# A change to a kernel

A Trainium2 kernel in raw Bass. Each change is traced through the code before it is run; then its result is given, and at the end why.

## The inputs

From the reference program:

~~~python
kernel_name = 'mk_prb_d2_jaxref_r8_587b2d'
~~~

The reference program's inputs, by name, type and shape:

~~~text
L0_attn_query: float32 [4, 1024, 128]
L0_attn_key: float32 [4, 256, 128]
L0_attn_value: float32 [4, 256, 128]
L0_attn_in_proj_weight: float32 [384, 128]
L0_attn_out_proj_weight: float32 [128, 128]
L0_ffn_w_gate: float32 [352, 128]
L0_ffn_w_up: float32 [352, 128]
L0_ffn_w_down: float32 [128, 352]
L1_attn_Wq: float32 [128, 128]
L1_attn_Wk: float32 [128, 128]
L1_attn_Wv: float32 [128, 128]
L1_attn_Wo: float32 [128, 128]
L1_attn_bo: float32 [128]
L1_attn_Wconv: float32 [128, 128, 3]
L1_ffn_gate_w: float32 [128, 8]
L1_ffn_bias: float32 [8]
L1_ffn_up_w: float32 [8, 128, 512]
L1_ffn_up_b: float32 [8, 512]
L1_ffn_down_w: float32 [8, 512, 128]
L1_ffn_down_b: float32 [8, 128]
L1_ffn_sw_up: float32 [128, 512]
L1_ffn_sb_up: float32 [512]
L1_ffn_sw_down: float32 [512, 128]
L1_ffn_sb_down: float32 [128]
~~~

## The kernel

This version passes the check below. Parts that the changes do not touch are left out, as marked.

~~~python
from contextlib import ExitStack
import concourse.bass as bass
from concourse import mybir
ALU = mybir.AluOpType
ACT = mybir.ActivationFunctionType
F32 = mybir.dt.float32
BF16 = mybir.dt.bfloat16
F32R = mybir.dt.float32r
I32 = mybir.dt.int32
U32 = mybir.dt.uint32
AX = mybir.AxisListType
P = 128
B, T, E = 4, 1024, 128
H, D = 16, 8
TILES = B * T // P
CHUNK = 512
CHUNKS = B * T // CHUNK
CT = CHUNK // P
INNER = 352
FPB = 16
STRIDE = 3
KEYS1 = 1 + (T - STRIDE) // STRIDE + 1
EXPERTS, HID = 8, 512
HT = HID // P
GH = 4
GROUPS = H // GH
PARTS = 3
# ... lines 28 to 30 left out
EPS = 1e-5
# ... lines 32 to 35 left out
START = 1
COLUMN_US, LOAD_US, PASS_US, LANE_US, REDUCE_US, EXP_US, EXP_COLUMN_US, TAIL_US, STORE_US, LOADED_US = (
# ... lines 38 to 40 left out
BANKS = 3
BANK_USES = ("fill", "turn_max", "turn_out")
COUNTS = {
    "project": """
        xn_ready xq_steps xn_turned xnt_copied q_projected k_projected v_projected xq_turned xqt_copied
        heads_done rests_done middles_done tails_done v_copied
        q_stored0 q_stored1 k_stored0 k_stored1""",
    "ffn": """
        operand_cleared gate_up_done silu_done hidden_steps magic_done hq_ready hq_turned hqt_copied down_done y_added""",
    "attention": """
# ... lines 51 to 60 stand in the diff
        cut_done cut_stored0 cut_stored1 x_head x_tail x_turned up_done gelu_done heads_act heads_dve tails_done
        down_done sums_read y_turned rows_done pairs_added totals_added bias_added o_turned ot_copied projected
        x_added res_steps res_ready""",
}
TOPK = 2
SLOT_TILES = (B * T * TOPK - EXPERTS) // CHUNK + EXPERTS
SLOTS = SLOT_TILES * CHUNK
ROW = E + 2
# ... lines 69 to 72 left out
BATCH_CUTS = CUTS // (B - 1)
# ... lines 74 to 77 left out
def prime(eng, semaphores):
    for semaphore in semaphores.values():
        eng.sem_inc(semaphore, START)
def wait_apart(eng, semaphore, value, passed):
    eng.wait_ge(semaphore, value)
    eng.sem_inc(passed, 1)
def fp4_scales(eng, x, amax, scale, inverse, step, base, scale_free=None):
    eng.tensor_reduce(amax, x, AX.X, ALU.max, apply_absolute_value=True).then_inc(step, 1)
    eng.wait_ge(step, base + 1)
    if scale_free is not None:
        eng.wait_ge(*scale_free)
    eng.tensor_scalar(scale, amax, 1.0 / 6.0, 1e-12, ALU.mult, ALU.max).then_inc(step, 1)
# ... lines 90 to 107 left out
def moments(dve, stats, mean, var, tmp, step, base):
    n_half = P // 2
    dve.tensor_tensor(mean, stats[:, :, 1], stats[:, :, 4], ALU.add).then_inc(step, 1)
    dve.tensor_tensor(tmp, stats[:, :, 1], stats[:, :, 4], ALU.subtract).then_inc(step, 1)
    dve.tensor_tensor(var, stats[:, :, 2], stats[:, :, 5], ALU.add).then_inc(step, 1)
    dve.wait_ge(step, base + 3)
    dve.tensor_scalar(mean, mean, 0.5, None, ALU.mult).then_inc(step, 1)
    dve.scalar_tensor_tensor(tmp, tmp, 0.25, tmp, ALU.mult, ALU.mult).then_inc(step, 1)
    dve.wait_ge(step, base + 5)
    dve.scalar_tensor_tensor(var, var, 1.0 / (2 * n_half), tmp, ALU.mult, ALU.add).then_inc(step, 1)
def split_parts(pool, x, rest, parts, step, base, passed):
    pool.tensor_scalar(parts[:, 0, :], x, 1.0, 0.0, ALU.mult, ALU.add).then_inc(step, 1)
    pool.wait_ge(step, base + 1)
    pool.tensor_tensor(rest, x, parts[:, 0, :], ALU.subtract).then_inc(step, 1)
    wait_apart(pool, step, base + 2, passed)
    pool.tensor_scalar(parts[:, 1, :], rest, 1.0, 0.0, ALU.mult, ALU.add).then_inc(step, 1)
    pool.wait_ge(step, base + 3)
    pool.tensor_tensor(parts[:, 2, :], rest, parts[:, 1, :], ALU.subtract).then_inc(step, 1)
ROW_PARTS = ((0, 3), (3, 2), (5, 1))
Q_ORDER, K_ORDER = range(PARTS), range(PARTS - 1, -1, -1)
LOADS = 4 * len(ROW_PARTS)
STORES = 16 * PARTS
def store_parts(sp, where, order, parts, first, count, stored):
    for row, part in enumerate(order):
        dst = where[:, row, :, :, bass.ds(first, count)].rearrange("g d a t -> g (d a) t")
        sp.dma_start(dst, parts[:, part, :]).then_inc(stored, 16)
def load_operands(sp, sb, dram, layer, keys, b, g):
    loaded = sb["loaded"][g]
    for odd in range(2):
        r0 = PROWS * odd
        for product, n in ROW_PARTS:
            rows = slice(r0 + product * D, r0 + (product + n) * D)
            src = dram[f"q{layer}"][2 * g + odd, 0:n, :, :, bass.ds(b * T, T)].rearrange("n d a t -> (n d) a t")
            sp.dma_start(sb["qp"][g][rows, odd:GH:2, 0:T], src).then_inc(loaded, 16)
            src = dram[f"k{layer}"][2 * g + odd, PARTS - n:PARTS, :, :, bass.ds(b * keys, keys)].rearrange("n d a t -> (n d) a t")
            sp.dma_start(sb["kp"][g][rows, :, 0:keys], src).then_inc(loaded, 16)
# ... lines 144 to 150 left out
    for i, (where, rows, stored) in enumerate((("q0", Q_ORDER, "q_stored"), ("k0", K_ORDER, "k_stored"))):
# ... lines 152 to 154 left out
def first_projection(nc, io, sb, dram):
    with ExitStack() as ctx:
        def tmp(name, shape, dt=F32):
            return ctx.enter_context(nc.sbuf_tensor(name, shape, dt))
        def sem(name):
            return ctx.enter_context(nc.semaphore(name))
        def bank(name):
            return ctx.enter_context(nc.psum_tensor(name, [P, 512], F32))
# ... lines 163 to 165 left out
        stats, var, mtmp = tmp("n_stats", [P, TILES, 6]), tmp("n_var", [P, TILES]), tmp("n_tmp", [P, TILES])
        NB = CHUNK // FPB
        xn = [tmp(f"n_xn{i}", [P, CHUNK]) for i in range(2)]
        xv, xm, xq = (tmp(n, [P, CHUNK]) for n in ("n_v", "n_m", "n_xq"))
        am, sc, inv = (tmp(n, [P, NB]) for n in ("n_am", "n_sc", "n_inv"))
        xnt = tmp("n_xnt", [P, CHUNK])
        parts = qk_parts(sb)
        p_xn, p_xq, p_v, p_w = bank("n_pxn"), bank("n_pxq"), bank("n_pv"), bank("n_pw")
        p_qk = [[bank(f"n_p{name}{par}") for name in "qk"] for par in range(2)]
        w_zero, w_in, x_in, qkv_in = sem("w_zero"), sem("w_in"), [sem(f"x_in{b}") for b in range(B)], sem("qkv_in")
        stats_done, moment_steps, root_steps = sem("stats_done"), sem("moment_steps"), sem("root_steps")
# ... lines 177 to 182 left out
        BT = T // P
        s = sb["counts"]["project"]
        blocks = lambda a: a[:, :].rearrange("p (a b) -> p a b", b=FPB)
        X = sb["x"]
        block = ctx.enter_context(nc.Block())
        @block.sync
        def _(sp):
            x_view = io["x"].rearrange("b (g p) e -> p (b g) e", p=P)
            for b in range(B):
                tiles = slice(b * T // P, (b + 1) * T // P)
# ... lines 193 to 206 left out
        def _(pool):
            def root(b):
                tiles = slice(b * BT, (b + 1) * BT)
                pool.wait_ge(moment_steps, 6 * (b + 1))
                pool.tensor_scalar(var[:, tiles], var[:, tiles], 1.0, EPS, ALU.mult, ALU.add).then_inc(root_steps, 1)
                pool.wait_ge(root_steps, 2 * b + 1)
                pool.tensor_tensor(sb["rstd"][:, tiles], var[:, tiles], sb["minus_half"][:, tiles], ALU.pow)\
                    .then_inc(root_steps, 1)
# ... lines 215 to 261 left out
        def _(dve):
            def statistics(b):
                tiles = slice(b * BT, (b + 1) * BT)
# ... lines 265 to 268 left out
                moments(dve, stats[:, tiles, :], sb["mean"][:, tiles], var[:, tiles], mtmp[:, tiles], moment_steps, 6 * b)
            def normalise(n):
                if n % (BT // CT) == 0:
                    dve.wait_ge(root_steps, 2 * (n * CT // BT + 1))
                    dve.wait_ge(moment_steps, 6 * (n * CT // BT + 1))
                if n >= 2:
                    dve.wait_ge(s["xn_turned"], n - 1)
                for t in range(CT):
                    g = n * CT + t
                    dve.tensor_scalar(xn[n % 2][:, t * P:(t + 1) * P], X[:, g, :], sb["mean"][:, g:g + 1],
                                      sb["rstd"][:, g:g + 1], ALU.subtract, ALU.mult).then_inc(s["xn_ready"], 1)
# ... lines 280 to 306 left out
            def turn_xn(n):
                pe.wait_ge(s["xn_ready"], (n + 1) * CT)
                if n:
                    pe.wait_ge(s["xnt_copied"], n)
                for t in range(CT):
                    last = pe.transpose(p_xn[:, t * P:(t + 1) * P], xn[n % 2][:, t * P:(t + 1) * P], sb["ident"][:, :])
                last.then_inc(s["xn_turned"], 1)
# ... lines 314 to 320 left out
            def project(n):
                pe.wait_ge(s["xnt_copied"], n + 1)
                if n >= 2:
                    pe.wait_ge(s["tails_done"], 2 * (n - 1))
                for i, done in enumerate(("q_projected", "k_projected")):
                    pe.matmul(p_qk[n % 2][i][:, :], sb["wqkv"][:, i * E:(i + 1) * E], xnt[:, :],
                              start=True, stop=True, skip_group_check=True).then_inc(s[done], 1)
# ... lines 328 to 373 left out
            def copy_xn(n):
                act.wait_ge(s["xn_turned"], n + 1)
                if n:
                    act.wait_ge(s["v_projected"], n)
                act.activation(xnt[:, :], p_xn[:, :], ACT.Copy).then_inc(s["xnt_copied"], 1)
# ... lines 379 to 427 left out
def quantised_ffn(nc, sb, dram):
    with ExitStack() as ctx:
        def tmp(name, shape, dt=F32):
            return ctx.enter_context(nc.sbuf_tensor(name, shape, dt))
        def bank(name):
            return ctx.enter_context(nc.psum_tensor(name, [P, 512], F32))
# ... lines 434 to 543 left out
            def add(i):
                act.wait_ge(s["down_done"], START + i + 1)
                act.activation(sb["x"][:, 2 * i:2 * i + 2, :].rearrange("p a e -> p (a e)"), p_down[i % 2][:, 0:2 * P],
                               ACT.Copy).then_inc(s["y_added"], 1)
# ... lines 548 to 591 left out
class Geometry:
    def __init__(self, layer):
        self.layer = layer
        self.keys = T if layer == 0 else KEYS1
        self.key_tiles = -(-self.keys // P)
        self.fills, self.steps = [], []
# ... lines 598 to 611 left out
        for c in range(T // CHUNK):
            last_key = (c + 1) * CHUNK - 1 if layer == 0 else ((c + 1) * CHUNK - 1) // STRIDE
            reach = P if layer == 0 else P * STRIDE
            for kt in range(last_key // P + 1):
# ... lines 616 to 619 left out
                self.steps.append(dict(c=c, kt=kt, rows=min(P, self.keys - kt * P), off=off, mask=mask,
                                       first=kt == 0, last=kt == last_key // P))
        self.F, self.S = len(self.fills), len(self.steps)
        self.masked = [n for n, st in enumerate(self.steps) if st["mask"]]
        self.split = 5 if layer == 0 else 4
    def order(self):
        S, F, units = self.S, self.F, B * GROUPS
# ... lines 627 to 636 left out
        order, pe, dve, act, pool, use = [], 0, 0, 0, 0, 0
# ... lines 638 to 640 left out
        turns, outs, emptied, sums_free, before = [], [], [], 0, None
        while sums < units * S or outs:
            n, k, half = pairs // (2 * S), pairs // 2 % S, pairs % 2
            at = n + steps_share[k]
            bank = max(pe, banks[use % BANKS] + PASS_US)
# ... lines 646 to 662 left out
            if what in BANK_USES:
                mine, use = use % BANKS, use + 1
# ... lines 665 to 712 left out
def counted_before(layer):
    geo = Geometry(0)
# ... lines 715 to 721 left out
def attention(nc, io, sb, dram, layer):
    geo = Geometry(layer)
    F, S, M = geo.F, geo.S, len(geo.masked)
    v_all = sb[f"v{layer}"]
    mask_s = [sb["mask_s0"][:, :]] if layer == 0 else [sb["mask_s1"][:, r, :] for r in range(STRIDE)]
    with ExitStack() as ctx:
        def tmp(name, shape, dt=F32):
            return ctx.enter_context(nc.sbuf_tensor(f"a{layer}_{name}", shape, dt))
        def sem(name):
            return ctx.enter_context(nc.semaphore(f"a{layer}_{name}"))
# ... lines 732 to 761 left out
        def cut(pool, b, i):
            at = BATCH_CUTS * b + i
            wait_apart(pool, sb["raw_in"][i % 2], 16 * (BATCH_CUTS // 2 * b + i // 2 + 1), sb["passed"])
            wait_apart(pool, e[f"cut_stored{i % 2}"], START + 16 * (BATCH_CUTS // 2 * b + i // 2), sb["passed"])
            pool.tensor_scalar(parts[i % 2][:, 0, :], raw[i % 2][:, :], 1.0, 0.0, ALU.mult, ALU.add)\
                .then_inc(e["cut_done"], 1)
            pool.wait_ge(e["cut_done"], START + 2 * at + 1)
            pool.tensor_tensor(parts[i % 2][:, 1, :], raw[i % 2][:, :], parts[i % 2][:, 0, :].bitcast(F32), ALU.subtract)\
                .then_inc(e["cut_done"], 1)
        @block.sync
        def _(sp):
# ... lines 773 to 779 stand in the diff
                if what == "end" and layer == 0 and n < (B - 1) * GROUPS:
                    b, ends = n // GROUPS, n % GROUPS * 2 + k
                    if 2 <= ends < 2 + BATCH_CUTS:
                        cut_store(sp, b, ends - 2)
                    for i in {0: (0, 1)}.get(ends, (ends,)):
                        if i < BATCH_CUTS and ends != 1:
                            raw_load(sp, b, i)
                if what == "turn_max":
# ... lines 788 to 793 stand in the diff
                use += what in BANK_USES
        @block.gpsimd
        def _(pool):
            def stage(n):
                kt, full = geo.key_tiles, geo.keys // P
                f0 = n % GROUPS * GH * D
                v0 = n // GROUPS * kt
                dst = sb["vh"][n % 2]
                last = pool.tensor_copy(dst[:, 0:full, :, 0:D],
# ... lines 803 to 811 left out
            def zero_unseen(n, k, half):
# ... lines 813 to 815 left out
                wait_apart(pool, s["exp_done"], since["exp_done"] + 2 * (n * S + k) + half + 1, sb["passed"])
# ... lines 817 to 845 left out
        def _(pe):
# ... lines 847 to 850 left out
            def fill(n, k, use):
# ... lines 852 to 854 left out
                bank, w, nh = fresh_bank(use), f["width"], len(f["heads"])
# ... lines 856 to 892 left out
            def weigh(n, k):
# ... lines 894 to 901 left out
                for j in range(GH):
                    last = pe.matmul(p_o[VW * j:VW * (j + 1), st["off"]:CHUNK], sb["vh"][n % 2][0:st["rows"], st["kt"], j, :],
                                     probs[local % RING][0:st["rows"], j, st["off"]:CHUNK],
                                     start=st["first"], stop=st["last"], tile_position=(0, VW * j),
                                     skip_group_check=True)
# ... lines 907 to 942 left out
        def _(dve):
# ... lines 944 to 953 left out
            def tail(n, use):
                base = geo.split * n
                top = tops[n % 2]
# ... lines 957 to 959 left out
                    dve.tensor_tensor(later, later, tops_lead[n % 2][:, :, :], ALU.max).then_inc(s["split_steps"], 1)
# ... lines 961 to 968 left out
                dve.tensor_copy(top_parts[:, 1, :, :], top_rest[:, :, :]).then_inc(s["split_steps"], 1)
                dve.wait_ge(s["split_steps"], since["split_steps"] + base + 3)
                dve.tensor_tensor(top_parts[:, 2, :, :], top_rest[:, :, :], top_parts[:, 1, :, :], ALU.subtract)\
                    .then_inc(s["split_steps"], 1)
# ... lines 973 to 988 left out
            for what, n, k, part in order:
                if what == "fill":
                    fill(n, k, use)
                if what == "tail":
                    tail(n, use)
                if what == "turn_max":
                    copy_max(n, use)
                if what == "turn_out":
                    scale_out(n, k, use)
# ... lines 998 to 1008 stand in the diff
    pool.tensor_copy(sb["rows"][:, :, E:E + 1].bitcast(I32), sb["home"][:, choice, :].unsqueeze(2)).then_inc(p["rows_set"], 1)
    pool.tensor_copy(sb["rows"][:, :, E + 1:E + 2], sb["gates"][:, :, choice].unsqueeze(2)).then_inc(p["rows_set"], 1)
    pool.wait_ge(p["rows_set"], START + 2 * choice + 2)
def between_layers(nc, sb, dram):
    BT = T // P
    KT = -(-KEYS1 // P)
    with ExitStack() as ctx:
        def tmp(name, shape, dt=F32):
# ... lines 1017 to 1028 stand in the diff
        den = tmp("den", [P, BT])
        counted, spread = tmp("counted", [P, EXPERTS], I32), tmp("spread", [P, EXPERTS])
        upto, ends, base = tmp("upto", [P, EXPERTS, EXPERTS]), tmp("ends", [P, EXPERTS]), tmp("base", [P, EXPERTS])
# ... lines 1032 to 1141 stand in the diff
                pe.wait_ge(s["router_steps"], START + RS * B)
                pe.wait_ge(s["x_added"], START + CHUNKS)
                pe.matmul(p_y[:, 0:groups], sb["earlier"][:, :], sb["hot_sum"][:, :, :].rearrange("p t e -> p (t e)"),
                          start=True, stop=False, skip_group_check=True)
                for t in range(TILES):
                    later = TILES - t
                    last = pe.matmul(p_y[:, (t + 1) * EXPERTS:groups], sb["ones"][:, :],
# ... lines 1149 to 1268 stand in the diff
                ranks = p_y[:, 0:TILES * EXPERTS].rearrange("p (t e) -> p t e", e=EXPERTS)
                totals = p_y[:, TILES * EXPERTS:(TILES + 1) * EXPERTS]
                every = [P, TOPK, TILES, EXPERTS]
                dve.wait_ge(plan["ranked"], START + 1)
                dve.tensor_scalar(counted[:, :], totals, float(CHUNK - 1), None, ALU.add).then_inc(step, 1)
                dve.wait_ge(step, START + 1)
                dve.tensor_scalar(counted[:, :], counted[:, :], (1 << 31) - CHUNK, None, ALU.bitwise_and).then_inc(step, 1)
# ... lines 1276 to 1278 left out
                dve.tensor_tensor(upto[:, :, :], sb["upto"][:, :, :],
                                  spread[:, :].unsqueeze(1).broadcast_to([P, EXPERTS, EXPERTS]), ALU.mult).then_inc(step, 1)
                dve.wait_ge(step, START + 4)
                dve.tensor_reduce(ends[:, :], upto[:, :, :], AX.X, ALU.add).then_inc(step, 1)
                dve.wait_ge(step, START + 5)
                dve.tensor_tensor(base[:, :], ends[:, :], spread[:, :], ALU.subtract).then_inc(step, 1)
# ... lines 1285 to 1288 left out
                dve.tensor_tensor(place[:, :, :], ranks, base[:, :].unsqueeze(1).broadcast_to([P, TILES, EXPERTS]), ALU.add)\
                    .then_inc(step, 1)
                dve.tensor_reduce(expert_f[:, :], passed_by[:, :, :], AX.X, ALU.add).then_inc(step, 1)
                dve.wait_ge(step, START + 9)
                for i in range(TOPK):
                    dve.tensor_tensor(chosen[:, i, :, :], sb["hot"][:, i, :, :], place[:, :, :], ALU.mult).then_inc(step, 1)
                dve.tensor_scalar(sb["expert_of"][:, :], expert_f[:, :], float(EXPERTS - 1), None, ALU.min).then_inc(step, 1)
                dve.wait_ge(step, START + 12)
                dve.tensor_reduce(slot_f[:, :, :], chosen[:, :, :, :], AX.X, ALU.add).then_inc(step, 1)
# ... lines 1298 to 1306 stand in the diff
    UPS = JOBS * HT
    BEHIND = 3
    with ExitStack() as ctx:
        def tmp(name, shape, dt=F32):
            return ctx.enter_context(nc.sbuf_tensor("e_" + name, shape, dt))
        def bank(name):
            return ctx.enter_context(nc.psum_tensor("e_" + name, [P, 512], F32))
# ... lines 1314 to 1325 left out
        o_t = tmp("o_t", [P, CHUNK])
        res = [tmp(f"res{i}", [P, CT, P]) for i in range(2)]
        top, inv = tmp("top", [P, CT]), tmp("inv", [P, CT])
        p_up = [bank(f"pup{i}") for i in range(UR)]
        p_dn = [bank(f"pdn{i}") for i in range(2)]
        p_x, p_t, p_a, p_y = bank("px"), bank("pt"), bank("pa"), bank("py")
# ... lines 1332 to 1337 left out
        X = sb["x"]
# ... lines 1339 to 1355 left out
        def run(step):
            for m in range(HT * (JOBS + 1) + 1):
                step(m, m // HT, m % HT)
        @block.sync
        def _(sp):
# ... lines 1361 to 1395 left out
            for n in range(CHUNKS):
                for i in range(TOPK):
                    first = i * B * T + n * CHUNK
# ... lines 1399 to 1407 left out
        def _(pool):
# ... lines 1409 to 1423 left out
            for n in range(CHUNKS):
                pool.wait_ge(chosen_in[n // 2], 2 * 16 * TOPK)
                tiles = slice(n * CT, (n + 1) * CT)
# ... lines 1427 to 1433 left out
        def _(pe):
# ... lines 1435 to 1438 left out
            def up(m, j, h):
# ... lines 1440 to 1448 left out
                cols = slice(h * P, (h + 1) * P)
# ... lines 1450 to 1475 left out
            def turn_o(n):
                pe.wait_ge(s["ot_copied"], START + n)
                for t in range(CT):
                    last = pe.transpose(p_t[:, t * P:(t + 1) * P], sb["o"][:, n * CT + t, :], sb["ident"][:, :])
                last.then_inc(s["o_turned"], 1)
            def project(n):
                pe.wait_ge(s["ot_copied"], START + n + 1)
                pe.wait_ge(s["x_added"], START + n)
                for t in range(CT):
                    last = pe.matmul(p_a[:, t * P:(t + 1) * P], o_t[:, t * P:(t + 1) * P], sb["wo1"][:, :],
                                     start=True, stop=True)
                last.then_inc(s["projected"], 1)
# ... lines 1488 to 1586 left out
                dve.tensor_tensor(xc, xc, p_a[:, :].rearrange("p (t e) -> p t e", e=E), ALU.add).then_inc(s["x_added"], 1)
# ... lines 1588 to 1623 left out
        sb = {}
# ... lines 1625 to 1660 left out
        sb["counts"] = {stage: {n: ctx.enter_context(nc.semaphore(f"{stage}_{n}")) for n in names.split()}
                        for stage, names in COUNTS.items()}
        sb["loaded"] = [ctx.enter_context(nc.semaphore(f"loaded{g}")) for g in range(GROUPS)]
        sb["passed"] = ctx.enter_context(nc.semaphore("passed"))
        sb["later_in"] = ctx.enter_context(nc.semaphore("later_in"))
        dram = {f"{name}{layer}": nc.dram_tensor(f"{name}{layer}_parts", [2 * GROUPS, rows, D, 2, B * n], BF16,
                                                 kind="Internal").ap()
                for name, rows, layer, n in (("q", PARTS, 0, T), ("k", PARTS, 0, T),
                                             ("q", PARTS, 1, T), ("k", PARTS, 1, KEYS1))}
# ... lines 1670 to 1674 left out
            sb["v1"] = attentions.enter_context(nc.sbuf_tensor("v1", [P, B * -(-KEYS1 // P), E], F32))
# ... lines 1676 to 1678 left out
            sb["q1_parts"] = [attentions.enter_context(nc.sbuf_tensor(f"q1_kept{i}", [P, PARTS, CHUNK], BF16))
                              for i in range(2)]
# ... lines 1681 to 1692 left out
    rows = lambda v: np.ascontiguousarray(np.broadcast_to(v, (P,) + v.shape))
# ... lines 1694 to 1718 left out
~~~

## The check

Each version is built for the chip and then run in the instruction-level simulator with its race detector on. The run must end, and the outputs must be finite and agree with the reference within bounds. A version can fail by a data race, a semaphore race, a deadlock, NaN or inf, wrong values, a read of memory that it has not written, or a refusal by the build. The simulator fills memory that was never written with NaN and refuses most reads of bytes that still belong to an earlier tile. The race detector takes semaphore waits and drains, with what follows from them, as order. Queue order serves between TensorE's matmuls and transposes, except in the row-tile case below; on another engine it does not order a compute instruction's write after an earlier compute instruction's read, whatever the distance. It also counts as data races, when nothing orders them, two engines on one PSUM bank and 32-partition quadrant, reads included; two matmuls from different row tiles of one tiling mode into one bank and quadrant; and two Pool instructions in which different Q7 cores both read or both write the same 16 partitions, the cores being counted from each operand's start partition. A wait on an engine's compute instruction covers its earlier compute instructions. Most reads of SBUF or PSUM bytes last written under another tensor's name are refused, padding included.

## Change 1, to the kernel above

~~~diff
--- before.py
+++ after.py
@@ -51,10 +51,10 @@
         banks_filled banks_read split_steps maxima_stored scores_t_ready
         exp_done unseen_zeroed pv_done v_staged o_copied inverse_done""",
     "between": """
-        o_staged o_turned ot_copied projected x_added stats_done moment_steps root_steps xn_ready
-        xn_turned xnt_copied rows_kept xnt_saved q_projected q_copied split_steps q_stored logits_done conv_done
-        conv_copied k_projected k_copied v_projected v_copied k_stored router_steps sigmoid_done
-        conv_split""",
+        o_turned ot_copied projected x_added stats_done moment_steps root_steps xn_ready xn_turned xnt_copied
+        q_projected heads_done rests_done middles_done tails_done q_stored0 q_stored1 logits_done conv_done conv_copied
+        k_projected k_heads_done k_rests_done k_middles_done k_tails_done k_stored v_projected v_copied
+        router_steps sigmoid_done""",
     "plan": """
         ranked plan_steps rows_set""",
     "experts": """
@@ -773,7 +773,9 @@
             if layer == 1:
                 store_q1(sp, sb, dram, B - 1, 1)
                 store_k1(sp, sb, dram, B - 1)
-                sp.wait_ge(sb["counts"]["between"]["q_stored"], START + STORES * CHUNKS)
+                load_operands(sp, sb, dram, layer, geo.keys, 0, 1)
+                for par in range(2):
+                    sp.wait_ge(sb["counts"]["between"][f"q_stored{par}"], START + STORES * CHUNKS // 2)
                 sp.wait_ge(sb["counts"]["between"]["k_stored"], START + STORES * B)
             use = 0
             for what, n, k, part in order:
@@ -788,6 +790,8 @@
                     sp.wait_ge(s["banks_read"], read(use))
                     sp.dma_start(sb["qp"][n % GROUPS][KROWS:KROWS + PARTS, :, :].rearrange("r j t -> r (j t)"),
                                  top_rows[:, :]).then_inc(s["maxima_stored"], 16)
+                    if layer == 1 and n + 2 < GROUPS:
+                        load_operands(sp, sb, dram, layer, geo.keys, 0, n + 2)
                 if what == "next_load":
                     sp.wait_ge(s["scores_t_ready"], since["scores_t_ready"] + 2 * S * (n + 1))
                     load_operands(sp, sb, dram, layer, geo.keys, n // GROUPS + 1, n % GROUPS)
@@ -998,11 +1002,11 @@
                 use += what in BANK_USES
 def store_q1(sp, sb, dram, b, c):
     s = sb["counts"]["between"]
-    sp.wait_ge(s["split_steps"], START + 4 * (2 * b + c + 1))
-    store_parts(sp, dram["q1"], Q_ORDER, sb["q1_parts"][c], b * T + c * CHUNK, CHUNK, s["q_stored"])
+    sp.wait_ge(s["tails_done"], START + 2 * b + c + 1)
+    store_parts(sp, dram["q1"], Q_ORDER, sb["q1_parts"][c], b * T + c * CHUNK, CHUNK, s[f"q_stored{c}"])
 def store_k1(sp, sb, dram, b):
     s = sb["counts"]["between"]
-    sp.wait_ge(s["conv_split"], START + 4 * (b + 1))
+    sp.wait_ge(s["k_tails_done"], START + b + 1)
     store_parts(sp, dram["k1"], K_ORDER, sb["k1_parts"], b * KEYS1, KEYS1, s["k_stored"])
 def set_rows(pool, sb, choice):
     p = sb["counts"]["plan"]
@@ -1017,12 +1021,10 @@
             return ctx.enter_context(nc.sbuf_tensor("b_" + name, shape, dt))
         def bank(name):
             return ctx.enter_context(nc.psum_tensor("b_" + name, [P, 512], F32))
-        o_st, o_t, xn = tmp("o_st", [P, CHUNK]), tmp("o_t", [P, CHUNK]), tmp("xn", [P, CHUNK])
-        xnt = tmp("xnt", [P, T])
-        kct, kf, qf, rest = tmp("kct", [P, KEYS1]), tmp("kf", [P, KEYS1]), tmp("qf", [P, CHUNK]), tmp("rest", [P, CHUNK])
+        o_t, kct = tmp("o_t", [P, CHUNK]), tmp("kct", [P, KEYS1])
         q_parts, k_parts = sb["q1_parts"], sb["k1_parts"]
-        stats, mean, var, rstd, mtmp = (tmp("stats", [P, CT, 6]), tmp("mean", [P, CT]), tmp("var", [P, CT]),
-                                        tmp("rstd", [P, CT]), tmp("mtmp", [P, CT]))
+        stats, var, mtmp = tmp("stats", [P, TILES, 6]), tmp("var", [P, TILES]), tmp("mtmp", [P, TILES])
+        mean, rstd = sb["mean"], sb["rstd"]
         logit, sig = tmp("logit", [P, BT, EXPERTS]), tmp("sig", [P, BT, EXPERTS])
         top, where = tmp("top", [P, BT, 8]), tmp("where", [P, BT, 8], U32)
         where_f = tmp("where_f", [P, BT, 2])
@@ -1032,110 +1034,112 @@
         place, chosen = tmp("place", [P, TILES, EXPERTS]), tmp("chosen", [P, TOPK, TILES, EXPERTS])
         slot_f = tmp("slot_f", [P, TOPK, TILES])
         passed_by, expert_f = tmp("passed_by", [P, SLOT_TILES, EXPERTS]), tmp("expert_f", [P, SLOT_TILES])
-        p_t, p_y, p_xn, p_q, p_r, p_c, p_k, p_v = (bank(n) for n in "pt py pxn pq pr pc pk pv".split())
+        p_t, p_y, p_xn, p_c, p_k, p_v = (bank(n) for n in "pt py pxn pc pk pv".split())
+        p_q = [bank(f"pq{i}") for i in range(2)]
+        routed = p_v[:, KT * P:KT * P + BT * EXPERTS]
         s = sb["counts"]["between"]
         plan = sb["counts"]["plan"]
         RS = 1 + 2 * BT + 8
-        X = sb["x"]
+        X, xnt = sb["x"], sb["big"]
+        TURN, PROJECT, ADD, NORMALISE = 4, 3, 2, 1
+        steps = range(-TURN, CHUNKS + 2)
+        is_chunk = lambda n: 0 <= n < CHUNKS
+        tiles = lambda n: slice(n * CT, (n + 1) * CT)
+        cols = lambda n: slice(n * CHUNK, (n + 1) * CHUNK)
+        ended = lambda i: i // 2 - 1 if i >= 2 and i % 2 == 0 else None
+        lagged = lambda i: (i - 1) // 2 - 1 if i >= 3 and i % 2 == 1 else None
         block = ctx.enter_context(nc.Block())
-        def run(eng, chunk, batch=None):
-            with eng.Fori(0, B - 1) as b:
-                for c in range(2):
-                    chunk(2 * b + c + 1, 2 * b + c, b, c, more=True)
-                if batch:
-                    batch(b)
-            chunk(CHUNKS - 1, CHUNKS - 2, B - 1, 0)
-            chunk(None, CHUNKS - 1, B - 1, 1)
-            if batch:
-                batch(B - 1)
         @block.gpsimd
         def _(pool):
-            def root(n):
-                wait_apart(pool, s["moment_steps"], START + 6 * (n + 1), sb["passed"])
-                pool.tensor_scalar(var[:, :], var[:, :], 1.0, EPS, ALU.mult, ALU.add).then_inc(s["root_steps"], 1)
+            for n in range(CHUNKS):
+                pool.wait_ge(s["moment_steps"], START + 6 * (n + 1))
+                pool.tensor_scalar(var[:, tiles(n)], var[:, tiles(n)], 1.0, EPS, ALU.mult, ALU.add).then_inc(s["root_steps"], 1)
                 pool.wait_ge(s["root_steps"], START + 2 * n + 1)
-                pool.tensor_tensor(rstd[:, :], var[:, :], sb["minus_half"][:, 0:CT], ALU.pow)\
+                pool.tensor_tensor(rstd[:, tiles(n)], var[:, tiles(n)], sb["minus_half"][:, 0:CT], ALU.pow)\
                     .then_inc(s["root_steps"], 1)
-            def chunk(following, n, b, c, more=False):
-                if following is not None:
-                    root(following)
-                pool.wait_ge(s["q_copied"], START + n + 1)
-                wait_apart(pool, s["q_stored"], START + STORES * (2 * b), sb["passed"])
-                split_parts(pool, qf[:, :], rest[:, :], q_parts[c][:, :, :], s["split_steps"], START + 4 * n,
-                            sb["passed"])
-                pool.wait_ge(s["split_steps"], START + 4 * n + 4)
-            def batch(b):
-                pool.wait_ge(s["k_copied"], START + b + 1)
-                wait_apart(pool, s["k_stored"], START + STORES * b, sb["passed"])
-                split_parts(pool, kf[:, :], rest[:, 0:KEYS1], k_parts[:, :, :], s["conv_split"], START + 4 * b,
-                            sb["passed"])
-                pool.wait_ge(s["conv_split"], START + 4 * b + 4)
-            root(0)
-            run(pool, chunk, batch)
         @block.sync
         def _(sp):
-            store_q1(sp, sb, dram, 0, 0)
-            store_q1(sp, sb, dram, 0, 1)
-            store_k1(sp, sb, dram, 0)
-            sp.wait_ge(s["q_stored"], START + STORES * 2)
-            sp.wait_ge(s["k_stored"], START + STORES)
-            for g in range(GROUPS):
-                load_operands(sp, sb, dram, 1, KEYS1, 0, g)
-            with sp.Fori(1, B - 1) as b:
-                store_q1(sp, sb, dram, b, 0)
-                store_q1(sp, sb, dram, b, 1)
-                store_k1(sp, sb, dram, b)
-            store_q1(sp, sb, dram, B - 1, 0)
+            for b in range(B):
+                for c in range(2):
+                    if 2 * b + c < CHUNKS - 1:
+                        store_q1(sp, sb, dram, b, c)
+                if b < B - 1:
+                    store_k1(sp, sb, dram, b)
+                if b == 1:
+                    for par in range(2):
+                        sp.wait_ge(s[f"q_stored{par}"], START + STORES)
+                    sp.wait_ge(s["k_stored"], START + STORES)
+                    load_operands(sp, sb, dram, 1, KEYS1, 0, 0)
         @block.tensor
         def _(pe):
             def turn_o(n):
-                pe.wait_ge(s["o_staged"], START + n + 1)
-                pe.wait_ge(s["ot_copied"], START + n)
+                if n:
+                    pe.wait_ge(s["ot_copied"], START + n)
                 for t in range(CT):
-                    last = pe.transpose(p_t[:, t * P:(t + 1) * P], o_st[:, t * P:(t + 1) * P], sb["ident"][:, :])
+                    last = pe.transpose(p_t[:, t * P:(t + 1) * P], sb["o"][:, n * CT + t, :], sb["ident"][:, :])
                 last.then_inc(s["o_turned"], 1)
             def project(n):
                 pe.wait_ge(s["ot_copied"], START + n + 1)
-                pe.wait_ge(s["x_added"], START + n)
+                if n:
+                    pe.wait_ge(s["x_added"], START + n)
                 for t in range(CT):
                     last = pe.matmul(p_y[:, t * P:(t + 1) * P], o_t[:, t * P:(t + 1) * P], sb["wout"][:, :],
                                      start=True, stop=True)
                 last.then_inc(s["projected"], 1)
-            def chunk(following, n, b, c, more=False):
-                if following is not None:
-                    turn_o(following)
+            def turn_xn(n):
                 pe.wait_ge(s["xn_ready"], START + CT * (n + 1))
+                if n:
+                    pe.wait_ge(s["xnt_copied"], START + n)
                 for t in range(CT):
-                    last = pe.transpose(p_xn[:, t * P:(t + 1) * P], xn[:, t * P:(t + 1) * P], sb["ident"][:, :])
+                    last = pe.transpose(p_xn[:, t * P:(t + 1) * P], sb["rows"][:, n * CT + t, 0:E], sb["ident"][:, :])
                 last.then_inc(s["xn_turned"], 1)
-                if following is not None:
-                    project(following)
+            def query(n):
                 pe.wait_ge(s["xnt_copied"], START + n + 1)
-                pe.wait_ge(s["q_copied"], START + n)
-                pe.matmul(p_q[:, :], sb["wq1"][:, :], xnt[:, c * CHUNK:(c + 1) * CHUNK], start=True, stop=True)\
-                    .then_inc(s["q_projected"], 1)
-                if c == 0:
-                    pe.wait_ge(s["router_steps"], START + RS * b)
+                if n >= 2:
+                    pe.wait_ge(s["tails_done"], START + n - 1)
+                pe.matmul(p_q[n % 2][:, :], sb["wq1"][:, :], xnt[:, cols(n)], start=True, stop=True,
+                          skip_group_check=True).then_inc(s["q_projected"], 1)
+            def route(n):
+                b = n // 2
+                if b and n % 2 == 0:
+                    pe.wait_ge(s["router_steps"], START + RS * (b - 1) + 1)
+                if b:
+                    pe.wait_ge(s["v_copied"], START + 2 * (b - 1 + n % 2))
                 for t in range(CT):
-                    g = c * CT + t
-                    last = pe.matmul(p_r[:, g * EXPERTS:(g + 1) * EXPERTS], xnt[:, g * P:(g + 1) * P],
-                                     sb["gw"][:, :], start=True, stop=True)
+                    g = n % 2 * CT + t
+                    last = pe.matmul(routed[:, g * EXPERTS:(g + 1) * EXPERTS],
+                                     xnt[:, n * CHUNK + t * P:n * CHUNK + (t + 1) * P], sb["gw"][:, :],
+                                     start=True, stop=True, skip_group_check=True)
                 last.then_inc(s["logits_done"], 1)
-            def batch(b):
-                pe.wait_ge(s["conv_copied"], START + 2 * b)
+            def take_off_q(n, part, copied):
+                pe.wait_ge(s[copied], START + n + 1)
+                pe.matmul(p_q[n % 2][:, :], sb["minus_identb"][:, :], q_parts[n % 2][:, part, :], start=False, stop=True,
+                          skip_group_check=True).then_inc(s["rests_done"], 1)
+            def take_off_k(b, part, copied):
+                pe.wait_ge(s[copied], START + b + 1)
+                pe.matmul(p_k[:, 0:KEYS1], sb["minus_identb"][:, :], k_parts[:, part, :], start=False, stop=True,
+                          skip_group_check=True).then_inc(s["k_rests_done"], 1)
+            def convolve(b):
+                pe.wait_ge(s["xnt_copied"], START + 2 * b + 2)
+                if b:
+                    pe.wait_ge(s["conv_copied"], START + 2 * b)
                 for j in range(STRIDE):
+                    first = b * T + j
                     last = pe.matmul(p_c[:, 0:KEYS1 - 1], sb["wconv"][:, j, :],
-                                     xnt[:, j:j + STRIDE * (KEYS1 - 2) + 1:STRIDE], start=(j == 0), stop=(j == 2))
+                                     xnt[:, first:first + STRIDE * (KEYS1 - 2) + 1:STRIDE], start=(j == 0), stop=(j == 2))
                 last.then_inc(s["conv_done"], 1)
+            def keys_values(b):
                 pe.wait_ge(s["conv_copied"], START + 2 * b + 2)
-                pe.wait_ge(s["k_copied"], START + b)
-                pe.matmul(p_k[:, 0:KEYS1], sb["wk1"][:, :], kct[:, :], start=True, stop=True)\
+                if b:
+                    pe.wait_ge(s["k_tails_done"], START + b)
+                    pe.wait_ge(s["v_copied"], START + 2 * b)
+                pe.wait_ge(s["router_steps"], START + RS * b + 1)
+                pe.matmul(p_k[:, 0:KEYS1], sb["wk1"][:, :], kct[:, :], start=True, stop=True, skip_group_check=True)\
                     .then_inc(s["k_projected"], 1)
-                pe.wait_ge(s["v_copied"], START + 2 * b)
                 for t in range(KT):
                     rows = min(P, KEYS1 - t * P)
                     last = pe.matmul(p_v[0:rows, t * P:(t + 1) * P], kct[:, t * P:t * P + rows], sb["wv1"][:, :],
-                                     start=True, stop=True)
+                                     start=True, stop=True, skip_group_check=True)
                 last.then_inc(s["v_projected"], 1)
             def rank():
                 groups = (TILES + 1) * EXPERTS
@@ -1149,120 +1153,141 @@
                                      sb["hot_sum"][:, t, :].unsqueeze(1).broadcast_to([P, later, EXPERTS]),
                                      start=False, stop=t == TILES - 1, skip_group_check=True)
                 last.then_inc(plan["ranked"], 1)
-            turn_o(0)
-            project(0)
-            run(pe, chunk, batch)
+            for i in steps:
+                if is_chunk(i):
+                    turn_xn(i)
+                if is_chunk(i - 1):
+                    take_off_q(i - 1, 0, "heads_done")
+                if ended(i) is not None:
+                    convolve(ended(i))
+                if lagged(i) is not None:
+                    take_off_k(lagged(i), 0, "k_heads_done")
+                if is_chunk(i + PROJECT):
+                    project(i + PROJECT)
+                if is_chunk(i):
+                    query(i)
+                    route(i)
+                if is_chunk(i - 1):
+                    take_off_q(i - 1, 1, "middles_done")
+                if ended(i) is not None:
+                    keys_values(ended(i))
+                if lagged(i) is not None:
+                    take_off_k(lagged(i), 1, "k_middles_done")
+                if is_chunk(i + TURN):
+                    turn_o(i + TURN)
             rank()
         @block.scalar
         def _(act):
             def copy_o(n):
                 act.wait_ge(s["o_turned"], START + n + 1)
-                act.wait_ge(s["projected"], START + n)
+                if n:
+                    act.wait_ge(s["projected"], START + n)
                 act.activation(o_t[:, :], p_t[:, :], ACT.Copy).then_inc(s["ot_copied"], 1)
-            def chunk(following, n, b, c, more=False):
-                if following is not None:
-                    copy_o(following)
+            def copy_xn(n):
                 act.wait_ge(s["xn_turned"], START + n + 1)
-                if c == 0:
+                act.activation(xnt[:, cols(n)], p_xn[:, :], ACT.Copy).then_inc(s["xnt_copied"], 1)
+            def head_q(n):
+                act.wait_ge(s["q_projected"], START + n + 1)
+                if n >= 2:
+                    act.wait_ge(s[f"q_stored{n % 2}"], START + STORES * (n // 2))
+                act.activation(q_parts[n % 2][:, 0, :], p_q[n % 2][:, :], ACT.Copy).then_inc(s["heads_done"], 1)
+            def rest_q(n, part, copied):
+                act.wait_ge(s["rests_done"], START + 2 * n + part)
+                act.activation(q_parts[n % 2][:, part, :], p_q[n % 2][:, :], ACT.Copy).then_inc(s[copied], 1)
+            def copy_convolved(b):
+                act.wait_ge(s["conv_done"], START + b + 1)
+                if b:
                     act.wait_ge(s["v_projected"], START + b)
-                    act.wait_ge(s["xnt_saved"], START + n)
-                    act.wait_ge(s["conv_copied"], START + 2 * b)
-                act.activation(xnt[:, c * CHUNK:(c + 1) * CHUNK], p_xn[:, :], ACT.Copy).then_inc(s["xnt_copied"], 1)
-                act.activation(sb["rows"][:, bass.ds(n * CT, CT), 0:E], xn[:, :].rearrange("p (t e) -> p t e", e=E),
-                               ACT.Copy).then_inc(s["rows_kept"], 1)
-                act.wait_ge(s["q_projected"], START + n + 1)
-                act.wait_ge(s["split_steps"], START + 4 * n)
-                act.activation(qf[:, :], p_q[:, :], ACT.Copy).then_inc(s["q_copied"], 1)
-            def batch(b):
-                act.wait_ge(s["conv_done"], START + b + 1)
                 act.activation(kct[:, 1:KEYS1], p_c[:, 0:KEYS1 - 1], ACT.Copy).then_inc(s["conv_copied"], 1)
-                act.wait_ge(s["xnt_copied"], START + 2 * b + 2)
-                act.activation(kct[:, 0:1], xnt[:, 0:1], ACT.Copy).then_inc(s["conv_copied"], 1)
+                act.activation(kct[:, 0:1], xnt[:, b * T:b * T + 1], ACT.Copy).then_inc(s["conv_copied"], 1)
+            def head_k_copy_v(b):
                 act.wait_ge(s["k_projected"], START + b + 1)
-                act.wait_ge(s["conv_split"], START + 4 * b)
-                act.activation(kf[:, :], p_k[:, 0:KEYS1], ACT.Copy).then_inc(s["k_copied"], 1)
+                if b:
+                    act.wait_ge(s["k_stored"], START + STORES * b)
+                act.activation(k_parts[:, 0, :], p_k[:, 0:KEYS1], ACT.Copy).then_inc(s["k_heads_done"], 1)
                 act.wait_ge(s["v_projected"], START + b + 1)
                 full = KEYS1 // P
-                act.activation(sb["v1"][:, bass.ds(b * KT, full), :],
+                act.activation(sb["v1"][:, b * KT:b * KT + full, :],
                                p_v[:, 0:full * P].rearrange("p (t f) -> p t f", f=P), ACT.Copy)\
                     .then_inc(s["v_copied"], 1)
                 rows = KEYS1 - full * P
-                act.activation(sb["v1"][0:rows, bass.ds(b * KT + full, 1), :],
-                               p_v[0:rows, full * P:(full + 1) * P].rearrange("p (t f) -> p t f", f=P), ACT.Copy)\
+                act.activation(sb["v1"][0:rows, b * KT + full, :], p_v[0:rows, full * P:(full + 1) * P], ACT.Copy)\
                     .then_inc(s["v_copied"], 1)
+            def rest_k(b, part, copied):
+                act.wait_ge(s["k_rests_done"], START + 2 * b + part)
+                act.activation(k_parts[:, part, :], p_k[:, 0:KEYS1], ACT.Copy).then_inc(s[copied], 1)
+            def sigmoid(b):
                 act.wait_ge(s["router_steps"], START + RS * b + 1)
                 act.activation(sig[:, :, :], logit[:, :, :], ACT.Sigmoid).then_inc(s["sigmoid_done"], 1)
-            copy_o(0)
-            run(act, chunk, batch)
+            for i in steps:
+                if is_chunk(i):
+                    copy_xn(i)
+                if ended(i) is not None:
+                    sigmoid(ended(i))
+                if is_chunk(i - 1):
+                    rest_q(i - 1, 1, "middles_done")
+                if ended(i) is not None:
+                    copy_convolved(ended(i))
+                if lagged(i) is not None:
+                    rest_k(lagged(i), 1, "k_middles_done")
+                if is_chunk(i):
+                    head_q(i)
+                if is_chunk(i - 1):
+                    rest_q(i - 1, 2, "tails_done")
+                if ended(i) is not None:
+                    head_k_copy_v(ended(i))
+                if lagged(i) is not None:
+                    rest_k(lagged(i), 2, "k_tails_done")
+                if is_chunk(i + TURN):
+                    copy_o(i + TURN)
         @block.vector
         def _(dve):
-            def stage_o(n):
-                dve.wait_ge(s["o_turned"], START + n)
-                dve.tensor_copy(o_st[:, :].rearrange("p (t e) -> p t e", e=E),
-                                sb["o"][:, bass.ds(n * CT, CT), :]).then_inc(s["o_staged"], 1)
-            def save(n, c):
-                dve.wait_ge(s["xnt_copied"], START + n + 1)
-                dve.tensor_copy(sb["big"][:, bass.ds(n * CHUNK, CHUNK)],
-                                xnt[:, c * CHUNK:(c + 1) * CHUNK]).then_inc(s["xnt_saved"], 1)
-            def normalise(n, beside):
-                tiles = bass.ds(n * CT, CT)
+            def add(n):
                 dve.wait_ge(s["projected"], START + n + 1)
-                dve.tensor_tensor(X[:, tiles, :], X[:, tiles, :], p_y[:, :].rearrange("p (t e) -> p t e", e=E), ALU.add)\
+                dve.tensor_tensor(X[:, tiles(n), :], X[:, tiles(n), :], p_y[:, :].rearrange("p (t e) -> p t e", e=E), ALU.add)\
                     .then_inc(s["x_added"], 1)
-                wait_apart(dve, s["x_added"], START + n + 1, sb["passed"])
-                for t in range(CT):
-                    dve.bn_stats(stats[:, t, :], X[:, bass.ds(n * CT + t, 1), :].rearrange("p a e -> p (a e)"))\
-                        .then_inc(s["stats_done"], 1)
+                dve.wait_ge(s["x_added"], START + n + 1)
+                for t in range(n * CT, (n + 1) * CT):
+                    dve.bn_stats(stats[:, t, :], X[:, t, :]).then_inc(s["stats_done"], 1)
                 dve.wait_ge(s["stats_done"], START + CT * (n + 1))
-                dve.wait_ge(s["root_steps"], START + 2 * n)
-                moments(dve, stats, mean[:, :], var[:, :], mtmp[:, :], s["moment_steps"], START + 6 * n)
-                beside()
+                moments(dve, stats[:, tiles(n), :], mean[:, tiles(n)], var[:, tiles(n)], mtmp[:, tiles(n)],
+                        s["moment_steps"], START + 6 * n)
+            def normalise(n):
                 dve.wait_ge(s["root_steps"], START + 2 * n + 2)
                 dve.wait_ge(s["moment_steps"], START + 6 * n + 6)
-                dve.wait_ge(s["xn_turned"], START + n)
-                dve.wait_ge(s["rows_kept"], START + n)
-                for t in range(CT):
-                    dve.tensor_scalar(xn[:, t * P:(t + 1) * P], X[:, bass.ds(n * CT + t, 1), :],
-                                      mean[:, t:t + 1], rstd[:, t:t + 1], ALU.subtract, ALU.mult)\
-                        .then_inc(s["xn_ready"], 1)
-            def chunk(following, n, b, c, more=False):
-                def beside():
-                    if more:
-                        stage_o(following + 1)
-                    save(n, c)
-                if following is not None:
-                    normalise(following, beside)
-                else:
-                    beside()
-            def batch(b):
-                step, base = s["router_steps"], RS * b
+                for t in range(n * CT, (n + 1) * CT):
+                    dve.tensor_scalar(sb["rows"][:, t, 0:E], X[:, t, :], mean[:, t:t + 1], rstd[:, t:t + 1],
+                                      ALU.subtract, ALU.mult).then_inc(s["xn_ready"], 1)
+            def logits(b):
                 dve.wait_ge(s["logits_done"], START + 2 * b + 2)
-                dve.tensor_tensor(logit[:, :, :], p_r[:, 0:BT * EXPERTS].rearrange("p (t e) -> p t e", e=EXPERTS),
+                dve.tensor_tensor(logit[:, :, :], routed.rearrange("p (t e) -> p t e", e=EXPERTS),
                                   sb["gbias"][:, :].unsqueeze(1).broadcast_to([P, BT, EXPERTS]), ALU.add)\
-                    .then_inc(step, 1)
-                wait_apart(dve, s["sigmoid_done"], START + b + 1, sb["passed"])
+                    .then_inc(s["router_steps"], 1)
+            def choose(b):
+                step, base = s["router_steps"], START + RS * b
+                dve.wait_ge(s["sigmoid_done"], START + b + 1)
                 for t in range(BT):
                     dve.max(top[:, t, :], sig[:, t, :]).then_inc(step, 1)
-                wait_apart(dve, step, START + base + 1 + BT, sb["passed"])
+                dve.wait_ge(step, base + 1 + BT)
                 for t in range(BT):
                     dve.max_index(where[:, t, :], top[:, t, :], sig[:, t, :]).then_inc(step, 1)
                 at = base + 1 + 2 * BT
-                dve.wait_ge(step, START + at)
+                dve.wait_ge(step, at)
                 dve.tensor_copy(where_f[:, :, :], where[:, :, 0:2]).then_inc(step, 1)
                 dve.tensor_tensor(den[:, :], top[:, :, 0], top[:, :, 1], ALU.add).then_inc(step, 1)
-                dve.wait_ge(step, START + at + 2)
+                dve.wait_ge(step, at + 2)
                 wide = [P, BT, EXPERTS]
                 iota = sb["iota8"][:, :].unsqueeze(1).broadcast_to(wide)
-                tiles = bass.ds(b * BT, BT)
-                hot, hot2 = (sb["hot"][:, i, tiles, :] for i in range(TOPK))
+                mine = slice(b * BT, (b + 1) * BT)
+                hot, hot2 = (sb["hot"][:, i, mine, :] for i in range(TOPK))
                 dve.tensor_tensor(hot, iota, where_f[:, :, 0:1].broadcast_to(wide), ALU.is_equal).then_inc(step, 1)
                 dve.tensor_tensor(hot2, iota, where_f[:, :, 1:2].broadcast_to(wide), ALU.is_equal).then_inc(step, 1)
                 dve.tensor_scalar(den[:, :], den[:, :], 1e-6, None, ALU.add).then_inc(step, 1)
-                wait_apart(dve, step, START + at + 5, sb["passed"])
+                dve.wait_ge(step, at + 5)
                 dve.reciprocal(den[:, :], den[:, :]).then_inc(step, 1)
-                dve.tensor_tensor(sb["hot_sum"][:, tiles, :], hot, hot2, ALU.add).then_inc(step, 1)
-                dve.wait_ge(step, START + at + 7)
-                dve.tensor_tensor(sb["gates"][:, tiles, :], top[:, :, 0:TOPK],
+                dve.tensor_tensor(sb["hot_sum"][:, mine, :], hot, hot2, ALU.add).then_inc(step, 1)
+                dve.wait_ge(step, at + 7)
+                dve.tensor_tensor(sb["gates"][:, mine, :], top[:, :, 0:TOPK],
                                   den[:, :].unsqueeze(2).broadcast_to([P, BT, TOPK]), ALU.mult).then_inc(step, 1)
             def place_tokens():
                 step = plan["plan_steps"]
@@ -1298,9 +1323,15 @@
                 dve.wait_ge(step, START + 13)
                 dve.tensor_copy(sb["slots"][:, :, :], slot_f[:, :, :]).then_inc(step, 1)
             dve.memset(sb["hot_sum"][:, TILES:TILES + 1, :], 0.0)
-            stage_o(0)
-            normalise(0, lambda: stage_o(1))
-            run(dve, chunk, batch)
+            for i in steps:
+                if ended(i) is not None:
+                    logits(ended(i))
+                if is_chunk(i + NORMALISE):
+                    normalise(i + NORMALISE)
+                if is_chunk(i + ADD):
+                    add(i + ADD)
+                if ended(i) is not None:
+                    choose(ended(i))
             place_tokens()
 def experts(nc, sb, dram, io, out):
     JOBS = CHUNKS + SLOT_TILES
~~~

### Trace

1. Hunks in order.
 - `COUNTS["between"]`: 30 names replace 28. Out go `o_staged`, `rows_kept`, `xnt_saved`, `q_copied`, `split_steps`, `q_stored`, `k_copied`, `conv_split`; in come head, rest, middle and tail counters for q and k, and `q_stored0/1`.
 - Attention SP prologue: loads group 1 itself and waits on two `q_stored` semaphores.
 - Attention `turn_max`: loads group n+2 for n = 0, 1.
 - `store_q1`, `store_k1`: wait on `tails_done`, `k_tails_done`.
 - `between_layers` allocation: staging tiles removed; `stats`, `var`, `mtmp` span all tiles; `mean`, `rstd` come from `sb`; `p_q` is two banks; `routed` lives in `p_v`; `xnt` is `sb["big"]`.
 - Engine bodies: unrolled and skewed; Pool does only roots; parts are split by PE and ACT through `minus_identb`.
 - `place_tokens` call: the same, after the new loop.

2. Space. Banks are pt, py, pxn, pc, pk, pv plus pq0 and pq1: 8 of 8. KEYS1 = 342 and KT = 3, so `routed` is `p_v[:, 384:448]`, inside 512. SBUF shrinks, since `o_st`, `xn`, `xnt`, `kf`, `qf`, `rest` go and `stats` grows to only 768 bytes.

3. Bank `p_v` has three users. Can ACT or DVE read it while PE writes?
 - Step 2: DVE `logits(0)` waits `logits_done` START+2, which is `route(1)`. `route(2)` waits `router_steps` START+1, so it follows that read. `keys_values(0)` waits `router_steps` START+1 too.
 - ACT's copies wait `v_projected` START+1. The next PE write is `route(3)`, with `v_copied` START+2*(1-1+1) = START+2, both copies of batch 0.
 - `logits(1)` waits `route(3)`, so it follows ACT's copies.
 - Middle: `route(4)` waits `router_steps` START+26 and `v_copied` START+2. Last: `keys_values(3)` at step 8 waits START+76. Each `start=True` clears bits, not data, as the Trainium skill's PSUM page states, and nothing accumulates here. Ordered.

4. `p_q` alternates PE, ACT, PE. `head_q(n)` waits `q_projected`; `take_off_q(n,0)` waits `heads_done` START+n+1; `rest_q(n,1)` waits `rests_done` START+2n+1; `take_off_q(n,1)` waits `middles_done`; `rest_q(n,2)` waits START+2n+2. `query(n)` restarts the bank after `tails_done` START+n-1, the tail of n-2. The `start=False` additions follow a full-width start in a bank private to that parity. `p_k` has the same chain, closed by `k_tails_done` START+b in `keys_values`.

5. Is a parts buffer overwritten early? `head_q(2)` waits `q_stored0` START+48, three DMAs of 16. PE's reads of chunk 0's parts precede `query(2)` in PE order, and `head_q(2)` waits that. `head_k_copy_v(b)` waits `k_stored` START+48b. Both close.

6. Can a store semaphore be met by mixed increments? Chunk 2 is stored after `tails_done` START+3, hence after `head_q(2)`, hence after chunk 0's full 48. So SP's wait at b = 1 for START+48 finds those increments already ordered before it. k1 follows `head_k_copy_v(1)`, which waited k0. In attention each parity has 4 stores: START+192 = START+48*8//2. Correct.

7. ACT reads `xnt[:, b*T:b*T+1]` that ACT itself wrote, and the old `xnt_copied` wait is gone. Is the read stale? `copy_convolved` waits `conv_done` START+b+1, and `convolve(b)` waited `xnt_copied` START+2b+2. The order passes through PE. `kct` reuse is closed by `v_projected` START+b. `convolve(3)` reads at most column 3072+2+1020 = 4094, inside 4096.

8. DVE reuse without queue order. `stats`, `var`, `mtmp`, `mean` and `rstd` use separate slices per chunk. `top`, `where`, `den` are rewritten by `choose(b+1)`, which waits `sigmoid_done`; `sigmoid(b+1)` waited `router_steps` START+25(b+1)+1, past all 25 steps of batch b (1+8+8+8). `logit` is rewritten after `choose(b)` waited for the sigmoid. Inside `choose`, `base` includes START, and the waits at +2, +5, +7 match the increments. `normalise` reads X after add's `x_added` wait, and waits both `moment_steps` and `root_steps`.

9. `p_t`, `o_t`, `p_y`, `p_xn`: `turn_o(n)` waits `ot_copied` START+n, `copy_o(n)` waits `projected` START+n, `project(n)` waits `x_added` START+n, `turn_xn(n)` waits `xnt_copied` START+n. `rows[:, t, 0:E]` is written by DVE in `normalise` before `turn_xn`, under its own name. `big` is written by `copy_xn` before each use.

10. Deadlock, by hand.
 - Step -4: `turn_o(0)`, `copy_o(0)`. Step -3: `project(0)`, `turn_o(1)`. Step -2: DVE `add(0)`, then PE `project(1)`.
 - Step 0: `project(3)` needs `add(2)`, which needs `project(2)` from step -1 and sits after `normalise(1)`, whose moments came from `add(1)`. It advances.
 - Step 2: `query(2)` needs chunk 0's tail, done by ACT in step 1. ACT `sigmoid(0)` needs only `logits(0)`, which leads DVE's step. `keys_values(0)` needs both conv copies, issued by ACT before `head_q(2)`; `query(2)` is already issued.
 - Step 4: `head_q(4)` needs the store of chunk 2; SP first waits k0's tail, from ACT step 3. Step 6: `head_q(6)` needs chunk 4's store, behind k1's tail of step 5. These are met.
 - Step 9: `lagged(9)` = 3 finishes k; `tails_done` reaches START+8 at step 8. `rank` then needs START+100 and `x_added` START+8. Ends.

11. Operand loads. The group 0 load follows SP's waits for batch 0's stores; group 1 follows in SP order; groups 2 and 3 come at turn_max 0 and 1. Batch 0's DRAM columns are disjoint from later stores. Could `fill(2)` on PE precede turn_max(0) in `order`, making SP and PE wait in a ring? The lines building `order` are left out; the printed ones do not show such an order.

12. Left-out declarations: the dtypes of `big` and `rows`, and `minus_identb`. `rows` is viewed as I32 by `bitcast`, which fits four bytes. `o` is transposed directly in `experts`, so that operand is already legal. A non-F32 `big` would be a build matter; no printed line shows one.

13. Weighing. No fault is found. The riskiest new access is the sharing of `p_v` by route, values and logits, closed by `pe.wait_ge(s["v_copied"], START + 2 * (b - 1 + n % 2))` together with the two `router_steps` waits. What risk remains lies in unseen declarations and the attention order. The forecast is that the version passes.

Verdict before the run: it passes the check (chance of passing: 77 in 100).

### Result

The version passed the check. It also gave the right result on a Trainium2 chip.

## Why change 1 passed

A near version failed with a data race:

~~~text
PsumBankConflict: PSUM bank conflict (core 0): PE WRITE(b_pv) and the earlier DVE READ(b_pv) both use PSUM bank 5, partitions 0-31, and nothing orders them: the earlier instruction is DVE instruction #1275 and engine PE is only synchronized with DVE instructions through #1263.
Prior Instruction I-11177 : DVE TensorTensor wait:S[between_logits_done]>=7 out=[dt.float32@b_logit_set:[[64, 128], [1, 64]]] in=[dt.float32@b_pv_set+384:[[512, 128], [1, 64]], dt.float32@gbias_set:[[8, 128], [0, 8], [1, 8]]] op=AluOpType.add  update:S[between_router_steps]++1
[cut]
~~~

From that version to this one:

~~~diff
--- before.py
+++ after.py
@@ -1037,5 +1037,5 @@
         p_t, p_y, p_xn, p_c, p_k, p_v = (bank(n) for n in "pt py pxn pc pk pv".split())
         p_q = [bank(f"pq{i}") for i in range(2)]
-        routed = [p_v[:, KT * P + i * BT * EXPERTS:KT * P + (i + 1) * BT * EXPERTS] for i in range(2)]
+        routed = p_v[:, KT * P:KT * P + BT * EXPERTS]
         s = sb["counts"]["between"]
         plan = sb["counts"]["plan"]
@@ -1102,9 +1102,11 @@
             def route(n):
                 b = n // 2
-                if b >= 2 and n % 2 == 0:
-                    pe.wait_ge(s["router_steps"], START + RS * (b - 2) + 1)
+                if b and n % 2 == 0:
+                    pe.wait_ge(s["router_steps"], START + RS * (b - 1) + 1)
+                if b:
+                    pe.wait_ge(s["v_copied"], START + 2 * (b - 1 + n % 2))
                 for t in range(CT):
                     g = n % 2 * CT + t
-                    last = pe.matmul(routed[b % 2][:, g * EXPERTS:(g + 1) * EXPERTS],
+                    last = pe.matmul(routed[:, g * EXPERTS:(g + 1) * EXPERTS],
                                      xnt[:, n * CHUNK + t * P:n * CHUNK + (t + 1) * P], sb["gw"][:, :],
                                      start=True, stop=True, skip_group_check=True)
@@ -1132,4 +1134,5 @@
                     pe.wait_ge(s["k_tails_done"], START + b)
                     pe.wait_ge(s["v_copied"], START + 2 * b)
+                pe.wait_ge(s["router_steps"], START + RS * b + 1)
                 pe.matmul(p_k[:, 0:KEYS1], sb["wk1"][:, :], kct[:, :], start=True, stop=True, skip_group_check=True)\
                     .then_inc(s["k_projected"], 1)
@@ -1258,5 +1261,5 @@
             def logits(b):
                 dve.wait_ge(s["logits_done"], START + 2 * b + 2)
-                dve.tensor_tensor(logit[:, :, :], routed[b % 2].rearrange("p (t e) -> p t e", e=EXPERTS),
+                dve.tensor_tensor(logit[:, :, :], routed.rearrange("p (t e) -> p t e", e=EXPERTS),
                                   sb["gbias"][:, :].unsqueeze(1).broadcast_to([P, BT, EXPERTS]), ALU.add)\
                     .then_inc(s["router_steps"], 1)
~~~

The easiest break was bank `b_pv`, shared by `routed`, the value products and DVE's read in `logits`. The rule comes from the message and the Trainium skill's PSUM page: different engines collide per bank and 32-partition quadrant, even on disjoint columns.

In the near version `routed` alternated column halves, and `route` waited only for `RS * (b - 2) + 1`. The message's `between_logits_done>=7` is START + 2*2 + 2, so the reader is `logits(2)`. The PE write is not named; likely it is `route(6)`. At steps 2 and 4, `project(5)` and `project(7)` wait for `add(4)` and `add(6)`, which DVE issues after `logits(0)` and `logits(1)`. At step 6 no `project` remains, so nothing puts `route(6)` after `logits(2)`.

`keys_values(2)` was already ordered: its `conv_copied` wait covers ACT's earlier `sigmoid(2)`, which waited for `logits(2)`.

The line that holds is `pe.wait_ge(s["router_steps"], START + RS * (b - 1) + 1)`: for `route(6)` it gives START + 51, the increment of `logits(2)`. The `v_copied` wait, START + 4 there, covers ACT's reads of batch 1. The near version on a chip: not run.

The trace in hindsight. Step 3 decided the case: it found three users of `p_v` and closed PE against DVE with the `router_steps` waits and PE against ACT with `v_copied`. Its samples of the `router_steps` wait, `route(2)`, `keys_values(0)`, `route(4)` and `keys_values(3)`, left out `route(6)`, the place where that wait is the only order; step 3 gave the wait's values and not its formula, which covers `route(6)` too. Step 11 left the attention order open, and step 12 the dtypes of `big` and `rows` and `minus_identb`, because lines were left out; the pass settles that they build and run in this version.

To carry over. When a software-pipelined loop shares a PSUM bank between engines, check the bank wait at the last trips too, where a stage that ordered the engines by accident has run out; disjoint columns of the bank give no protection.
